# A change to a kernel

A Trainium2 kernel in raw Bass. Each change is traced through the code before it is run; then its result is given, and at the end why.

## The inputs

From the reference program:

~~~python
kernel_name = 'mk_gnn_resnorm_d4_gnn_r64_5759e9'
~~~

The reference program's inputs, by name, type and shape:

~~~text
x: float32 [100000, 32]
src: int32 [25000]
dst: int32 [25000]
edge_attr3_2x32: float32 [25000, 2, 32]
edge_attr_3: float32 [25000, 3]
edge_attr_32: float32 [25000, 32]
edge_weight: float32 [25000]
L0_gnn_w1: float32 [1, 64]
L0_gnn_b1: float32 [64]
L0_gnn_w2: float32 [64, 384]
L0_gnn_b2: float32 [384]
L2_gnn_W1: float32 [96, 64]
L2_gnn_b1: float32 [64]
L2_gnn_W2: float32 [64, 32]
L2_gnn_b2: float32 [32]
L3_gnn_W1: float32 [32, 32]
L3_gnn_b1: float32 [32]
L3_gnn_W2s: float32 [32, 64]
L3_gnn_b2s: float32 [64]
L3_gnn_W2d: float32 [32, 64]
L3_gnn_b2d: float32 [64]
L3_gnn_attn: float32 [1, 2, 32]
~~~

## The kernel

This version passes the check below. Parts that the changes do not touch are left out, as marked.

~~~python
from contextlib import ExitStack
from functools import partial
from math import pi, sqrt
import concourse.bass as bass
from concourse import mybir
N_NODES, FEAT = 100000, 32
N_EDGES = 25000
P = 128
T = -(-N_EDGES // P)
E_PAD = P * T
FULL = N_EDGES // T
EVEN = FULL // 16 * 16
PIECES = [(0, EVEN), (EVEN, FULL)]
REST = N_EDGES - FULL * T
LOG_LO = 7
HI = -(-(N_NODES >> LOG_LO) // 16) * 16
PAD_DST, PAD_NEXT = 131071, 131070
SKIP = 1 << 20
HID0, PATHS = 64, 384
HEADS, HF = 2, 64
EPS = 1e-5
BIG = 1e38
ONE_VAR, ONE_EPS = 1 / 1.5625, EPS / 1.5625
TWO_VAR, TWO_EPS = (1.5625 + EPS) / 1.5625, EPS ** 2 / 1.5625
THREE_VAR, THREE_EPS = (6.25 + 1.5625 * EPS + EPS ** 2) / 6.25, EPS ** 3 / 6.25
NEG_SLOPE = 0.2
ENDS = 8
FEW = 64
FEWEST = 60
FEW2 = 24
FEWEST2 = 22
FIRST_OUT = [12, 24]
TOP = -(-T // 8) * 8
SLOTS = 2
Y0, C1 = 0.5 / sqrt(pi), sqrt(3 / (4 * pi))
K1, K2 = C1 / sqrt(6), sqrt(3 / (8 * pi))
NORM0, NORM1 = sqrt(4 * pi) / sqrt(16), sqrt(4 * pi) * sqrt(3) / sqrt(32)
GATHER_CHUNK = 28
CHUNKS = T // GATHER_CHUNK
SHORT_AFTER = 5
HIST_UNITS = GATHER_CHUNK // 2
HIST_SLOTS = HIST_UNITS // 2
QUADS = T // 4
EARLY = CHUNKS - 1
WINDOW = GATHER_CHUNK + 2 * ENDS
CHUNK_QUADS = GATHER_CHUNK // 4
MSG = GATHER_CHUNK * FEAT
TABLE_PARTS = [CHUNKS, 1, 1, CHUNKS, CHUNKS + 1]
def parts_until(k):
    return sum(TABLE_PARTS[:k + 1])
D_ROWS = 60
D_CHUNKS = N_NODES // (P * D_ROWS)
D_TAIL = N_NODES - D_CHUNKS * P * D_ROWS
TAIL_P, TAIL_ROWS = D_TAIL // 4, 4
NODE_STEPS = 3
N_WEIGHT_LOADS = 20
UNIT_ROWS = 12
D_UNITS = D_ROWS // UNIT_ROWS
PLAIN = 2
X_SLOTS, XP_SLOTS = 2, 3
DST_FIRST = 1
COPIES_FIRST = (4, 2)
PAIRS_PER_COPY = 2
EW_SLOTS = 3
QUADS_AHEAD = 8
SLACK_PAIRS, PAIRS_CAP = 14, 84
# ... lines 67 to 72 stand in the diff
    ALU, ACT, AX = mybir.AluOpType, mybir.ActivationFunctionType, mybir.AxisListType.X
    with ExitStack() as ctx:
        def sb(name, shape, dt=f32):
            return ctx.enter_context(nc.sbuf_tensor(name, shape, dt))
        def sem(name):
            return ctx.enter_context(nc.semaphore(name))
        def dram(name, shape, dt=f32):
            return nc.dram_tensor(name, shape, dt).ap()
        pos_table = dram("pos_table", (HI * P, 1))
        x_pos = dram("x_pos", (N_NODES, FEAT + 1))
        ew_turned_rows = dram("ew_turned_rows", (T, P))
        edge_sums = dram("edge_sums", (E_PAD, FEAT))
        edge_sums2 = dram("edge_sums2", (E_PAD, FEAT))
        tables = [dram(f"table_{k}", (E_PAD, FEAT + 1 if k < 2 else FEAT)) for k in range(5)]
        A_dst = sb("A_dst", [P, T, FEAT])
        src_words = sb("A_src", [P, T * (FEAT + 1)])
        src_wide = src_words[:].rearrange("p (t f) -> p t f", f=FEAT + 1)
        A_src = src_wide[:, :, 0:FEAT]
        A_sum = sb("A_sum", [P, T, FEAT])
        def edge_rows(words, width):
            return words[:, 0:T * width].rearrange("p (t f) -> p t f", f=width)
        msg_words = sb("A_msg", [P, T * (FEAT + 1) + 4])
        tmp_words = sb("A_tmp", [P, T * (FEAT + 1)])
        A_msg, msg_wide = edge_rows(msg_words, FEAT), edge_rows(msg_words, FEAT + 1)
        A_tmp, tmp_wide = edge_rows(tmp_words, FEAT), edge_rows(tmp_words, FEAT + 1)
        work = sb("work", [P, T, HF])
        work_flat = work[:].rearrange("p t f -> p (t f)")
        tmp_flat = tmp_words[:, 0:T * FEAT]
        def flat(ap):
            return ap.rearrange("p a b -> p (a b)")
        def carver(of):
            at = [0]
            def carve(parts, *dims, dt=f32):
                n = 1
                for d in dims:
                    n *= d
                words = n if dt in (f32, i32) else n // 2
                view = of[0:parts, at[0]:at[0] + words]
                at[0] += words
                assert at[0] <= of.shape[1]
                if dt is not f32:
                    view = view.bitcast(dt)
                if len(dims) == 2:
                    view = view.rearrange("p (a b) -> p a b", b=dims[1])
                if len(dims) == 3:
                    view = view.rearrange("p (a b c) -> p a b c", b=dims[1], c=dims[2])
                return view
            return carve
        src_i = tmp_words[:, T * FEAT:T * (FEAT + 1)].bitcast(i32)
        dst_i = sb("dst_i", [P, T], i32)
        nxt_i = sb("nxt_i", [P, T], i32)
        pos_i = sb("pos_i", [P, T], i32)
        out_i = sb("out_i", [P, T], i32)
        ew = msg_words[:, T * FEAT:T * (FEAT + 1) + 4]
        dst_f = sb("dst_f", [P, T])
        is_last = sb("is_last", [P, T])
        not_last = sb("not_last", [P, T])
        same = sb("same", [P, T])
        same_pen = sb("same_pen", [P, T])
        in_first = sb("in_first", [P, T])
        in_first_pen = sb("in_first_pen", [P, T])
        in_final = sb("in_final", [P, T])
        joined_pen = sb("joined_pen", [P, ENDS])
        dinv = sb("dinv", [P, T])
        stat = sb("stat", [P, T])
        std = sb("std", [P, T])
        r3 = sb("r3", [P, T])
        small = sb("small", [P, 4, T])
        small2 = sb("small2", [P, 4, T])
        idx_short = nxt_i
        idx_next = sb("idx_next", [P, T], i32)
        out_short = sb("out_short", [P, T], i32)
        same_short, in_first_short, dinv_short = small[:, 1, :], small[:, 2, :], small[:, 3, :]
# ... lines 146 to 159 left out
        seam_shift = sb("seam_shift", [32, P])
        carry = sb("carry", [P, 32])
# ... lines 162 to 181 left out
        zero_hot = sb("zero_hot", [P, P], f16)
        all_banks = ctx.enter_context(nc.psum_tensor("bank", [P, 8, 512], f32))
        banks = [all_banks[:, b, :] for b in range(8)]
# ... lines 185 to 197 left out
        carry_ready, carry_turned = sem("carry_ready"), sem("carry_turned")
# ... lines 199 to 226 left out
        e_h, e_hT, e_v, e_vused = sem("e_h"), sem("e_hT"), sem("e_v"), sem("e_vused")
        a_cat, a_turned, a_catT, a_mm = sem("a_cat"), sem("a_turned"), sem("a_catT"), sem("a_mm")
        a_act, a_used = sem("a_act"), sem("a_used")
        quad_rows = [[sem(f"quad_rows_{k}_{s}") for s in range(SLOTS)] for k in (3, 4)]
# ... lines 231 to 269 left out
        kept, run, before, run_end, spare = cv(P, T), cv(P, T), cv(P, T), cv(P, T), cv(P, TOP)
# ... lines 271 to 274 left out
        idx_f, kept2, run2, flag2, row2 = (cv(P, FEW) for _ in range(5))
# ... lines 276 to 316 left out
        def bcast(ap, n):
            return ap.unsqueeze(len(ap.shape)).to_broadcast(list(ap.shape) + [n])
        def mid(ap, n):
            return ap.unsqueeze(1).to_broadcast([ap.shape[0], n, ap.shape[1]])
        main = "(p t) -> p t"
        main3 = "(p t) f -> p t f"
        def pipeline(eng, *steps, after={}, loop=False, head=0):
            lag = len(steps) - 1
            def turn(i, parity):
                for k, step in enumerate(steps):
                    if step is None or isinstance(i, int) and not 0 <= i - k < QUADS:
                        continue
                    step(i - k, (parity - k) % SLOTS)
            i = 0
            while i < QUADS + lag:
                end = min([t for t in after if t >= i] + [QUADS - 1]) + 1
                pairs = (end - i) // 2
                if loop and i > lag + head and i % 2 == 0 and pairs > 1:
                    with eng.Fori(i // 2, i // 2 + pairs) as pair:
                        turn(pair * 2, 0)
                        turn(pair * 2 + 1, 1)
                    i += 2 * pairs
                else:
                    turn(i, i % 2)
# ... lines 341 to 343 left out
        def chunk(a, c):
            return a[:, c] if isinstance(c, slice) else a[:, c * GATHER_CHUNK:(c + 1) * GATHER_CHUNK]
        END_QUADS = ENDS // 4
        SEAM_TURN = 2 * END_QUADS + 2
        def quad_of(turn):
            if isinstance(turn, int) and turn < END_QUADS:
                return QUADS - END_QUADS + turn
            return turn - END_QUADS
        LAST_PIECE = T - ENDS - 4
        LAST_PIECES = [*range(CHUNKS - 1), slice((CHUNKS - 1) * GATHER_CHUNK, LAST_PIECE), slice(LAST_PIECE, T)]
# ... lines 354 to 359 left out
        HOOKS = dict(soft_max=12, exp_scores=13, weights=13, exp_rows=14, normalise=15, turn=16, take_turned=17, product=18,
# ... lines 361 to 376 left out
        def staggered(*steps):
            for i in range(max(lag + times for _, lag, times in steps)):
# ... lines 379 to 406 left out
        def _(sp):
# ... lines 408 to 487 left out
            ahead = [1] + [last + 1 for _, last, _ in NODE_PAIRS[:2]] + [D_CHUNKS // 2]
# ... lines 489 to 538 left out
        def _(pool):
# ... lines 540 to 555 left out
            pool.memset(zero_hot[:], 0.0)
# ... lines 557 to 572 left out
            def gather(column, of, idx, limit, done, columns=range(T), keep=None):
                for t in columns:
# ... lines 575 to 595 left out
            def gather_dst(columns, keep):
                gather(lambda t: A_dst[:, t, :], x, dst_i, node_limit, lambda t: dst_rows[t // GATHER_CHUNK], columns,
# ... lines 598 to 616 left out
            def short_columns(move, done, columns, keep=None):
                for t in columns:
# ... lines 619 to 621 left out
                if columns.stop < FEWEST:
# ... lines 623 to 701 left out
        def _(act):
# ... lines 703 to 762 left out
            for _ in range(COPIES_FIRST[0]):
# ... lines 764 to 766 left out
            for _ in range(COPIES_FIRST[1]):
# ... lines 768 to 784 left out
            nc.scalar.copy(msg_wide[:, FEW:T, 0:FEAT], same[:, 0:1].unsqueeze(2).to_broadcast([P, T - FEW, FEAT])).then_inc(msg_cleared, 1)
# ... lines 786 to 790 left out
            def bring_rows(c, j, s, nr):
                slot, parts, u = unit_sizes(c, j)
                width = (nr // 4) * parts
                act.wait_ge(n_turned, u + (1 + SLOTS * D_UNITS))
                act.wait_ge(n_mm, u + 1)
                nc.scalar.copy(n_xT[:, s, 0:width], banks[s][:, 0:width]).then_inc(n_xt, 1)
# ... lines 797 to 806 left out
            def node_norms(c):
# ... lines 808 to 813 left out
                def node_square(half):
                    rows = slice(half * (n_rows // 2), (half + 1) * (n_rows // 2))
# ... lines 816 to 894 left out
            def exp_scores(c):
                act.wait_ge(exp_req, c + 1)
                at = slice(weights_until(c - 1), weights_until(c))
                nc.scalar.activation(pair_c[:, at, :], pair_c[:, at, :], ACT.Exp).then_inc(exp_done, 1)
            def exp_last_scores():
                act.wait_ge(exp_req, EARLY + 1)
                nc.scalar.activation(pair_c[:, 0:ENDS, :], pair_c[:, 0:ENDS, :], ACT.Exp)
                at = slice(weights_until(EARLY - 1), T)
                nc.scalar.activation(pair_c[:, at, :], pair_c[:, at, :], ACT.Exp).then_inc(exp_done, 1)
            def exp_rows(rows, n):
                act.wait_ge(w_ready, n)
                nc.scalar.activation(rows, rows, ACT.Exp).then_inc(w_exp, 1)
            def take_turned(width, n):
                act.wait_ge(msg_turned, n)
                if width > 512:
                    nc.scalar.copy(msgT[:, 512:width], banks[7][:, 0:width - 512])
                width = min(width, 512)
                nc.scalar.copy(msgT[:, 0:width], banks[6][:, 0:width]).then_inc(msg_T, 1)
            def take_product(columns, n):
                act.wait_ge(msg_mm, n)
                to = A_msg[:, columns, :].rearrange("p t f -> p (t f)")
                width = min(to.shape[1], 512)
                if to.shape[1] > 512:
                    nc.scalar.copy(to[:, 512:], banks[7][:, 0:to.shape[1] - 512])
                nc.scalar.copy(to[:, 0:width], banks[6][:, 0:width]).then_inc(msg_out, 1)
            def take_sums(c):
                act.wait_ge(msg_mm, c + 1)
                if c == 0:
                    act.wait_ge(run_ready, 1)
                elif c == 1:
                    act.wait_ge(first_sums, 1)
                else:
                    act.wait_ge(f_centered, done["norm"] - CHUNKS + c - 1)
                nc.scalar.copy(run_same[:, :, 1:], mid(same[:, columns_of(c)], FEAT))
                nc.scalar.copy(sums_rows[:, 16:], banks[7][:, 0:MSG - 512].rearrange("p (t f) -> p t f", f=FEAT))
                nc.scalar.copy(sums_rows[:, 0:16], banks[6][:].rearrange("p (t f) -> p t f", f=FEAT)).then_inc(msg_out, 1)
            def columns_of(c):
                return slice(c * GATHER_CHUNK, (c + 1) * GATHER_CHUNK)
            first, early = slice(0, ENDS), range(EARLY)
            square, take_root = norm_steps(A_dst, A_msg, LAST_ORDER)
            n_long_reg = act.value_load(n_long[0:1, 0:1], min_val=0, max_val=E_PAD)
            with act.If(n_long_reg > ENDS):
                act.sem_inc(msg_T, EARLY)
                act.sem_inc(msg_out, EARLY)
                pipeline(act, None, copy_turned3, slope)
                exp_all()
                exp_rows(chunk(work, EARLY), 1)
                take_turned(MSG, EARLY + 1)
                take_product(columns_of(EARLY), EARLY + 1)
                act.wait_ge(msg_turned, EARLY + 2)
                act.sem_inc(msg_T, 1)
                act.wait_ge(msg_mm, EARLY + 2)
                act.sem_inc(msg_out, 1)
                for c in early:
                    exp_rows(chunk(work, c), c + 2)
                    take_turned(MSG, EARLY + c + 3)
                    take_product(columns_of(c), EARLY + c + 3)
                in_turn(square, take_root)
            with act.Else():
                after, late = in_time([
                    ("exp_scores", exp_scores, early), ("exp_rows", lambda c: exp_rows(chunk(work, c), c + 1), early),
                    ("take_turned", lambda c: take_turned(MSG, c + 1), early),
                    ("take_product", take_sums, early),
                    ("square", lambda c: square(c - 1), early[1:]), ("root", lambda c: take_root(c - 1), early[1:])])
                pipeline(act, None, copy_turned3, slope, after=after)
                for part in late:
                    part()
                exp_last_scores()
                exp_rows(chunk(work, EARLY), EARLY + 1)
                exp_rows(first_rows, EARLY + 2)
                take_turned(MSG, EARLY + 1)
                take_product(columns_of(EARLY), EARLY + 1)
                take_turned(ENDS * FEAT, EARLY + 2)
                take_product(first, EARLY + 2)
                for i in (CHUNKS - 2, CHUNKS - 1):
                    square(i)
                    take_root(i)
                act.sem_inc(msg_T, EARLY)
                act.sem_inc(msg_out, EARLY)
        @block.tensor
# ... lines 975 to 987 stand in the diff
            for h in range(2):
                nc.tensor.matmul(banks[6 + h][:, 0:half], zero_hot[:], iota16[:, 0:half], start=True, stop=False)
            pe.sem_inc(onehots_used, HIST_SLOTS)
            for i in range(T // GATHER_CHUNK):
                for k in range(HIST_UNITS):
                    slot = k % HIST_SLOTS
                    pe.wait_ge(onehots_ready, i * HIST_UNITS + (k + 1))
                    pe.wait_ge(lo_ready, i * HIST_UNITS + (k + 1))
                    for j in range(2):
                        for h in range(2):
                            last = nc.tensor.matmul(banks[6 + h][:, 0:half], lo_hot[:, 2 * slot + j, :],
                                                    hi_hot[:, 2 * slot + j, h * half:(h + 1) * half],
                                                    start=False, stop=False)
                    last.then_inc(onehots_used, 1)
            for h in range(2):
                last = nc.tensor.matmul(banks[6 + h][:, 0:half], zero_hot[:], iota16[:, 0:half], start=False, stop=True)
            last.then_inc(counted, 1)
            pe.wait_ge(loaded_edges, 96)
            turn(banks[0][:, 0:P], ew[:, 0:P], P)
            turn(banks[1][0:T - P, 0:P], ew[:, P:T], P).then_inc(ew_turned, 1)
            pe.wait_ge(count_copied, 1)
            for h in range(2):
                of = node_count[:, h * half:(h + 1) * half]
                nc.tensor.matmul(banks[2 + h][:, 0:half], upto, of, start=True, stop=True)
                last = nc.tensor.matmul(banks[4 + h][:, 0:half], all_ones, of, start=True, stop=True)
            last.then_inc(summed, 1)
            pe.wait_ge(pos_f_ready, 1)
            for k in range(7):
                n = min(P, HI - k * P)
                last = turn(banks[4 + k // 4][0:n, (k % 4) * P:(k % 4 + 1) * P], pos_f[:, k * P:k * P + n], P)
            last.then_inc(pos_turned, 1)
            for k in range(2):
                pe.wait_ge(ends_ready, k + 1)
                nc.tensor.matmul(banks[6 + k][0:32, 0:P], ones[:], diag[:], start=True, stop=True).then_inc(ends_turned, 1)
            pe.wait_ge(ends_ready, 3)
            turn(banks[6][0:1, 0:P], end_col[:, 0:1], P).then_inc(ends_turned, 1)
            seam(1)
            seam(1)
            for k in range(2):
                pe.wait_ge(weights_folded, k + 1)
                nc.tensor.matmul(banks[4 + k][:, 0:P], nodes_t[:], nodes_w[:, 0:P], start=True, stop=True).then_inc(cw_done, 1)
            pe.sem_inc(radial_ready, PAIRS_DEEP)
            pe.wait_ge(pos_int, 1)
            def radial_pair(i):
                for slot in range(SLOTS):
                    u = i * 2 + slot
                    pe.wait_ge(hid_ready, u + (1 + PAIRS_DEEP))
                    pe.wait_ge(radial_used, u + 1)
                    for j in range(2):
                        last = nc.tensor.matmul(banks[2 * (u % PAIRS_DEEP) + j][:, 0:PATHS], hid_rows[:, u % PAIRS_DEEP, j * P:(j + 1) * P],
                                                w2_rows[:], start=True, stop=True)
                    last.then_inc(radial_ready, 1)
            for i in range(SHORT_AFTER * GATHER_CHUNK // 4):
                radial_pair(i)
            pe.wait_ge(count_ready, 1)
            turn(banks[6][0:1, P:2 * P], most_edges[:], P)
            turn(banks[6][0:1, 0:P], spare[:, 0:1], P).then_inc(count_turned, 1)
            for i in range(SHORT_AFTER * GATHER_CHUNK // 4, QUADS):
                radial_pair(i)
            seam(32)
            pe.sem_inc(n_mm, SLOTS)
            pe.sem_inc(n_turned, SLOTS * D_UNITS)
            def nodes(window, chunks):
                units = [(c, *unit) for c in chunks
                         for unit in node_units(c % SLOTS, D_ROWS if c < D_CHUNKS else TAIL_ROWS)]
                def turn_rows(c, j, s, nr):
                    slot, parts = c % SLOTS, P if c < D_CHUNKS else TAIL_P
                    if j == 0:
                        pe.wait_ge(n_loaded[slot], c // SLOTS * 16 + 16)
                    pe.wait_ge(n_xt, c * D_UNITS + (j + 1))
                    for k in range(nr // 4):
                        r = j * UNIT_ROWS + 4 * k
                        last = turn(banks[s][:, k * parts:(k + 1) * parts],
                                    n_x[0:parts, slot, r:r + 4, :].rearrange("p r f -> p (r f)"), parts)
                    last.then_inc(n_turned, 1)
                def products(i, c, j, s, nr):
                    parts, u = P if c < D_CHUNKS else TAIL_P, c * D_UNITS + j
                    pe.wait_ge(n_xt, u + (1 + SLOTS))
                    pe.wait_ge(n_bank, u + 1)
                    for k in range(nr // 4):
                        for w in range(2):
                            last = nc.tensor.matmul(node_products(i, w)[0:parts, k * P:(k + 1) * P],
                                                    n_xT[:, s, k * parts:(k + 1) * parts],
                                                    nodes_w[:, w * P:(w + 1) * P], start=True, stop=True)
                    last.then_inc(n_mm, 1)
                turn_rows(*units[0])
                for i, unit in enumerate(units):
                    if i + 1 < len(units):
                        turn_rows(*units[i + 1])
                    if i == NODE_DEEP - 1 and window:
                        pe.wait_ge(seam_taken, window)
                    products(i, *unit)
            for window, chunks in enumerate(NODE_CHUNKS):
                nodes(window, chunks)
                if window + 1 < len(NODE_CHUNKS):
                    seam(32)
                if window == 0:
                    pe.wait_ge(count_ready, 2)
                    turn(banks[6][0:1, 0:P], end_col[:, 0:1], P).then_inc(count_turned, 1)
            seam(32)
            pe.sem_inc(e_turned, SLOTS)
            pe.sem_inc(e_h, SLOTS)
            pe.sem_inc(e_v, SLOTS)
            def turn_cat(q, slot):
                pe.wait_ge(e_cat, q + 1)
                pe.wait_ge(e_catT, q + 1)
                for j in range(4):
                    last = turn(banks[slot][0:96, j * P:(j + 1) * P], cat[:, slot, j, :], P)
                last.then_inc(e_turned, 1)
            def first_product(q, slot):
                pe.wait_ge(e_catT, q + (1 + SLOTS))
                pe.wait_ge(e_hT, q + 1)
                nc.tensor.matmul(banks[2 + slot][0:HID0, :], mw1_rows[:], cat_rows[:, slot, :],
                                 start=True, stop=True).then_inc(e_h, 1)
            def second_product(q, slot):
                pe.wait_ge(e_hT, q + (1 + SLOTS))
                pe.wait_ge(e_vused, q * 4 + 4)
                for j in range(4):
# ... lines 1106 to 1111 stand in the diff
            pe.sem_inc(a_turned, SLOTS)
            pe.sem_inc(a_mm, SLOTS)
            pe.sem_inc(res_mm, SLOTS)
# ... lines 1115 to 1120 stand in the diff
            def project(q, slot):
                pe.wait_ge(a_catT, q + (1 + SLOTS))
                pe.wait_ge(a_act, q + 1)
                pe.wait_ge(a_used, q + 1)
                for j in range(4):
                    last = nc.tensor.matmul(banks[2 + slot][:, j * P:(j + 1) * P],
                                            cat3_rows[:, slot, j * P:(j + 1) * P], gw2_rows[:], start=True, stop=True)
                last.then_inc(a_mm, 1)
                pe.wait_ge(res_used, q + 1)
                for j in range(4):
                    last = nc.tensor.matmul(banks[4 + slot][:, j * FEAT:(j + 1) * FEAT],
                                            cat3_rows[:, slot, j * P:(j + 1) * P], gw3_rows[:], start=True, stop=True)
                last.then_inc(res_mm, 1)
            def turn_messages(first_column, n_quads, n):
                pe.wait_ge(msg_ready, n)
                if n > 1:
                    pe.wait_ge(msg_out, n - 1)
                for k in range(n_quads):
                    t = first_column + 4 * k
                    last = turn(banks[6 + k // 4][:, k % 4 * P:(k % 4 + 1) * P],
                                A_msg[:, t:t + 4, :].rearrange("p t f -> p (t f)"), P)
                last.then_inc(msg_turned, 1)
            def message_product(n_quads, n):
                pe.wait_ge(msg_T, n)
                for k in range(n_quads):
                    last = nc.tensor.matmul(banks[6 + k // 4][:, k % 4 * P:(k % 4 + 1) * P],
                                            msgT[:, k * P:(k + 1) * P], gw1[:], start=True, stop=True)
                last.then_inc(msg_mm, 1)
            early = range(EARLY)
            after, late = in_time([("turn", lambda c: turn_messages(c * GATHER_CHUNK, CHUNK_QUADS, c + 1), early),
                                   ("product", lambda c: message_product(CHUNK_QUADS, c + 1), early)])
            pipeline(pe, turn_cat3, project, after=after)
            for part in [*after.get(QUADS + 1, ()), *late]:
                part()
            for _ in range(4):
                seam(2)
            turn_messages(EARLY * GATHER_CHUNK, CHUNK_QUADS, EARLY + 1)
            message_product(CHUNK_QUADS, EARLY + 1)
            turn_messages(0, ENDS // 4, EARLY + 2)
            message_product(ENDS // 4, EARLY + 2)
            seam(32)
            for c in early:
                turn_messages(c * GATHER_CHUNK, CHUNK_QUADS, EARLY + c + 3)
                message_product(CHUNK_QUADS, EARLY + c + 3)
            seam(32)
        @block.vector
        def _(v):
            ends_reg = []
            count = {"norm": 0, "seq": 0, "root": 0, "square": 0, "ends": 0, "turned": 0, "carry": 0}
            def step(ins):
                count["seq"] += 1
                ins.then_inc(dve_seq, 1)
                v.wait_ge(dve_seq, count["seq"])
            def done(ins, s, n):
                ins.then_inc(s, 1)
                v.wait_ge(s, n)
            def tt(o, a, b, op):
                return v.tensor_tensor(out=o, in0=a, in1=b, op=op)
            def ts(o, a, s1, op0, s2=None, op1=None):
                if op1 is None:
                    return v.tensor_scalar(o, a, s1, None, op0)
                return v.tensor_scalar(o, a, s1, s2, op0, op1)
            def stt(o, a, s, b, op0, op1):
                return v.scalar_tensor_tensor(out=o, in0=a, scalar=s, in1=b, op0=op0, op1=op1)
            def total(o, a, op=ALU.add):
                return v.tensor_reduce(out=o, in_=a, axis=AX, op=op)
            def root(ins):
                count["root"] += 1
                done(ins, var_ready, count["root"])
                v.wait_ge(std_ready, count["root"])
                step(v.reciprocal(std[:], std[:]))
            def norm_steps(a, make, finish, squares=A_sum, order=range(CHUNKS), centered=False):
                base = count["norm"]
                count["norm"] += len(order)
                def center(i):
                    c = order[i]
                    if centered:
                        make(c).then_inc(f_centered, 1)
                        return
                    step(make(c))
                    step(total(chunk(stat, c), chunk(a, c)))
                    step(ts(chunk(stat, c), chunk(stat, c), -1.0 / FEAT, ALU.mult))
                    tt(chunk(a, c), chunk(a, c), bcast(chunk(stat, c), FEAT), ALU.add).then_inc(f_centered, 1)
                def variance(i):
                    c = order[i]
                    v.wait_ge(f_squared, base + i + 1)
                    total(chunk(stat, c), chunk(squares, c)).then_inc(f_var, 1)
                def scale(i):
                    c = order[i]
                    v.wait_ge(f_std, base + i + 1)
                    step(v.reciprocal(chunk(std, c), chunk(std, c)))
                    finish(c, tt(chunk(a, c), chunk(a, c), bcast(chunk(std, c), FEAT), ALU.mult))
                return center, variance, scale
            def norm(a, make, finish, centered=False):
                in_turn(*norm_steps(a, make, finish, centered=centered))
            def seam(to, width, state_row, carry_row, mask, op0, op1, first, back=False, columns=None):
                e = 0 if back else to.shape[1] - 1
                count["ends"] += 1
                done(v.tensor_copy(end_col[:, 0:width], to[:, e, :]), ends_ready, count["ends"])
                v.wait_ge(ends_turned, count["ends"])
                w = slice(0, width)
                flip = slice(None, None, -1) if back else slice(None)
                step(v.tensor_tensor_scan(out=seam_state[w, flip], data0=rows[w, state_row, flip],
                                          data1=banks[6][w, 0:P][:, flip], initial=first, op0=op0, op1=op1))
                edge = P - 1 if back else 0
                step(v.memset(seam_shift[w, edge:edge + 1], first))
                count["carry"] += 1
                if back:
                    ins = tt(seam_shift[w, 0:P - 1], seam_state[w, 1:P], rows[w, carry_row, 0:P - 1], op0)
                else:
# ... lines 1231 to 1237 stand in the diff
                    step(last)
                def add_carry_few(at):
                    by_mask = carried[:, :, w]
                    step(tt(by_mask, bcast(mask[:, at], width), mid(carry[:, w], ENDS), op0))
                    step(tt(to[:, at, :], to[:, at, :], by_mask, op1))
                if columns:
                    return (add_carry_few if columns.stop - columns.start == ENDS else add_carry)(columns)
                columns = to.shape[1]
                before_it = dict(count)
                with v.If(ends_reg[0] > ENDS):
                    add_carry(slice(0, columns))
                    v.sem_inc(dve_seq, 1)
                count.update(before_it)
                with v.Else():
                    add_carry_few(slice(columns - ENDS, columns) if back else slice(0, ENDS))
            def scan(to, of, mask, op0, op1, first, back=False):
                flip = slice(None, None, -1) if back else slice(None)
                for f in range(of.shape[2]):
                    last = v.tensor_tensor_scan(out=to[:, flip, f], data0=mask[:, 0:of.shape[1]][:, flip], data1=of[:, flip, f],
                                                initial=first, op0=op0, op1=op1)
                return last
            def sums(to, of):
                step(scan(to, of, same, ALU.mult, ALU.add, 0.0))
                seam(to, of.shape[2], 0, 1, in_first, ALU.mult, ALU.add, 0.0)
            def maxima(to, of):
                step(scan(to, of, same_pen, ALU.add, ALU.max, -BIG))
                seam(to, of.shape[2], 2, 3, in_first_pen, ALU.add, ALU.max, -BIG)
            def spread(to, of, tmp, seams_passed=0):
                step(tt(tmp[:], of[:], bcast(is_last[:], of.shape[2]), ALU.mult))
                step(scan(to, tmp, not_last, ALU.mult, ALU.add, 0.0, back=True))
                if seams_passed:
                    v.wait_ge(carry_turned, seams_passed)
                seam(to, of.shape[2], 4, 5, in_final, ALU.mult, ALU.add, 0.0, back=True)
            v.memset(A_dst[:], 0.0).then_inc(gather_ok, 1)
            v.wait_ge(pads_ready, 2)
            v.wait_ge(consts_ready, 1)
            v.wait_ge(loaded_dst, 96)
            step(v.tensor_copy(dst_f[:], dst_i[:]))
            step(v.tensor_copy(stat[:], nxt_i[:]))
            step(tt(is_last[:], dst_f[:], stat[:], ALU.not_equal))
            step(ts(row_base[:], edge_no[:, 0:1], -1.0, ALU.add))
            step(ts(nxt_i[:], dst_i[:], LOG_LO, ALU.arith_shift_right))
            step(v.tensor_copy(hi_digit, nxt_i[:]))
            step(ts(nxt_i[:], dst_i[:], P - 1, ALU.bitwise_and))
            v.tensor_copy(lo_digit, nxt_i[:])
            done(ts(minus_lo, nxt_i[:], -1.0, ALU.mult), digits_ready, 1)
            for i in range(T // GATHER_CHUNK):
                for k in range(HIST_UNITS):
                    slot = k % HIST_SLOTS
                    v.wait_ge(onehots_used, i * HIST_UNITS + (k + 1))
                    t = [bass.ds(i * GATHER_CHUNK + (2 * k + j), 1) for j in range(2)]
                    ts(lo_hot[:, 2 * slot, :], iota16[:, 0:P], lo_digit[:, t[0]], ALU.is_equal)
                    ts(hi_hot[:, 2 * slot, :], iota16, hi_digit[:, t[0]], ALU.is_equal)
                    ts(hi_hot[:, 2 * slot + 1, :], iota16, hi_digit[:, t[1]], ALU.is_equal).then_inc(onehots_ready, 1)
            halves = [slice(h * HI // 2, (h + 1) * HI // 2) for h in range(2)]
            v.wait_ge(counted, 1)
            v.memset(pos_spare, 1.0)
            v.tensor_copy(node_count[:, halves[0]], banks[6][:, 0:HI // 2])
            done(v.tensor_copy(node_count[:, halves[1]], banks[7][:, 0:HI // 2]), count_copied, 1)
            v.wait_ge(summed, 1)
            for h, at in enumerate(halves):
                before_h = pos_run[:, at.start - 1:at.start] if h else 0.0
                step(v.tensor_tensor_scan(out=pos_run[:, at], data0=pos_spare[:, at], data1=banks[4 + h][:, 0:HI // 2],
                                          initial=before_h, op0=ALU.mult, op1=ALU.add))
            step(ts(pos_spare, node_count, 0.0, ALU.is_equal, float(SKIP), ALU.mult))
            for h, at in enumerate(halves):
                step(tt(pos_run[:, at], pos_run[:, at], banks[4 + h][:, 0:HI // 2], ALU.subtract))
                step(tt(pos_run[:, at], pos_run[:, at], banks[2 + h][:, 0:HI // 2], ALU.add))
            done(stt(pos_f, pos_run, -1.0, pos_spare, ALU.add, ALU.add), pos_f_ready, 1)
            v.wait_ge(pos_turned, 1)
            v.tensor_copy(pos_t[:, 0:4, :].rearrange("p k l -> p (k l)"), banks[4][:, :])
            v.tensor_copy(pos_t[:, 4:6, :].rearrange("p k l -> p (k l)"), banks[5][:, 0:2 * P])
            done(v.tensor_copy(pos_t[0:HI - 6 * P, 6, :], banks[5][0:HI - 6 * P, 2 * P:3 * P]), pos_int, 1)
# ... lines 1311 to 1345 left out
            degree, everywhere, one = (a[:].unsqueeze(2) for a in (r3, stat, dinv))
# ... lines 1347 to 1374 left out
            d = slice(32, 64)
# ... lines 1376 to 1379 left out
            for k in range(4):
                q = slice(32 * k, 32 * k + 32)
# ... lines 1382 to 1389 left out
            for w, n in ((gw1, P), (gw3, HF + 1)):
# ... lines 1391 to 1394 left out
                else:
                    for k in range(4):
                        q = slice(32 * k, 32 * k + 32)
# ... lines 1398 to 1402 left out
            def scan1(to, of, mask, back=False):
                flip = slice(None, None, -1) if back else slice(None)
                return v.tensor_tensor_scan(out=to[:, flip], data0=mask[:, flip], data1=of[:, flip], initial=0.0,
                                            op0=ALU.mult, op1=ALU.add)
            def make_short():
# ... lines 1408 to 1447 left out
                def take_top(r):
                    at = slice(8 * r, 8 * r + 8)
# ... lines 1450 to 1464 left out
                own = slice(0, T)
# ... lines 1466 to 1492 left out
            for c in range(CHUNKS):
                v.wait_ge(src_rows[c], 16 * GATHER_CHUNK)
                cols = slice(c * GATHER_CHUNK, (c + 1) * GATHER_CHUNK)
                vec_in = A_src[:, cols, 8:32].rearrange("p t (v i) -> p t v i", i=3)
                n3 = unit[:, cols, 0:3].unsqueeze(2).to_broadcast([P, GATHER_CHUNK, 8, 3])
# ... lines 1498 to 1512 left out
                for i in range(GATHER_CHUNK // 4):
                    for slot in range(SLOTS):
# ... lines 1515 to 1521 left out
                        tt(to[:, :, 0:256].rearrange("p j (a b) -> p j a b", b=16),
                           two[:, :, 0:256].rearrange("p j (a b) -> p j a b", b=16),
                           ff[:, at, :].unsqueeze(2).to_broadcast([P, 2, 16, 16]), ALU.mult)
                        for j in range(2):
                            rows_j = g5_words[:, bass.ds(t_in + j, 1), 0:48].rearrange("p a (i b) -> p (a i) b", b=16)
                            last = tt(to[:, j, 256:640].rearrange("p (u i b) -> p u i b", i=3, b=16),
                                      two[:, j, 256:384].rearrange("p (u b) -> p u b", b=16).unsqueeze(2)
                                      .to_broadcast([P, 8, 3, 16]),
                                      rows_j.unsqueeze(1).to_broadcast([P, 8, 3, 16]), ALU.mult)
# ... lines 1531 to 1536 left out
                n_first = unit[:, cols, 0:3].unsqueeze(2).to_broadcast([P, GATHER_CHUNK, 8, 3])
# ... lines 1538 to 1559 left out
            def node_chunk(c):
# ... lines 1561 to 1576 left out
                halves = [slice(half * (n_rows // 2), (half + 1) * (n_rows // 2)) for half in range(2)]
# ... lines 1578 to 1592 left out
            def first_hop(width):
                a_sum, by = A_sum[:, 0:width, :], bcast(dinv_short[:, 0:width], FEAT)
                step(scan(a_sum, msg_wide[:, 0:width, 0:FEAT], same_short, ALU.mult, ALU.add, 0.0))
                seam(a_sum, FEAT, 0, 1, in_first_short, ALU.mult, ALU.add, 0.0)
                head, rest = slice(0, FIRST_OUT[0]), slice(FIRST_OUT[0], width)
# ... lines 1598 to 1600 left out
                tt(tmp_wide[:, 0:width, 0:FEAT], a_sum, by, ALU.mult)
# ... lines 1602 to 1605 left out
            def second_list():
# ... lines 1607 to 1626 left out
                for r in range(FEW2 // 8):
                    at = slice(8 * r, 8 * r + 8)
# ... lines 1629 to 1636 left out
                few = slice(0, FEW2)
# ... lines 1638 to 1667 left out
            def use_second_list():
                few = slice(0, FEW2)
# ... lines 1670 to 1674 left out
            def second_hop(width, to_table):
                acc, by = A_tmp[:, 0:width, :], bcast(dinv2[:, 0:width], FEAT)
                v.tensor_copy(idx2[:, 0:width], msg_wide[:, 0:width, FEAT].bitcast(i32))
                step(scan(acc, msg_wide[:, 0:width, 0:FEAT], same2, ALU.mult, ALU.add, 0.0))
                if width == FEW2:
                    v.memset(A_msg[:, 0:width, :], 0.0).then_inc(gather_ok, 1)
# ... lines 1681 to 1684 left out
                if width == T:
                    v.wait_ge(table_stored, 16 * parts_until(2))
                    v.memset(A_msg[:, 0:width, :], 0.0).then_inc(gather_ok, 1)
            def third_hop(width):
                acc, msg, by = A_tmp[:, 0:width, :], A_msg[:, 0:width, :], bcast(dinv2[:, 0:width], FEAT)
# ... lines 1690 to 1713 left out
            for name in ("ends", "carry"):
# ... lines 1715 to 1728 left out
            for k, hop in ((1, lambda width: second_hop(width, A_msg[:] if width == T else A_msg[:, FEW:FEW + FEW2, :])),
# ... lines 1730 to 1780 left out
            def bring_rows(turn, slot):
                q = quad_of(turn)
                v.wait_ge(e_turned, turn + 1)
                v.tensor_copy(cat[:, slot, :, 32:64], quad(A_sum, q))
                v.tensor_copy(cat[:, slot, :, 64:96], quad(A_tmp, q))
                v.wait_ge(quad_rows[0][slot], turn * 32 + (64 - 32 * slot))
                tt(cat[:, slot, :, 0:32], quad(A_src, q), bcast(r1[:, bass.ds(q * 4, 4)], FEAT), ALU.mult).then_inc(e_cat, 1)
            def take(turn, slot):
                q = quad_of(turn)
                starts = isinstance(turn, int) and turn in (0, END_QUADS)
                rows_q = A_src[:, bass.ds(q * 4, 4), :]
                tt(rows_q, rows_q, bcast(r3[:, bass.ds(q * 4, 4)], FEAT), ALU.mult)
                v.wait_ge(e_v, turn + (1 + SLOTS))
                for j in range(4):
# ... lines 1795 to 1802 left out
                    done(ins, e_vused, turn * 4 + (j + 1 + 4 * SLOTS))
            def join_ends():
                last = slice(T - ENDS, T)
                step(tt(carried[:], bcast(joined_pen[:], FEAT), mid(A_sum[:, T - ENDS - 1, :], ENDS), ALU.add))
                step(tt(A_sum[:, last, :], A_sum[:, last, :], carried[:], ALU.max))
            def pass_seam():
                count["ends"] += 1
                count["carry"] += 1
# ... lines 1811 to 1821 left out
            with v.If(ends_reg[0] > ENDS):
                def pass_early():
                    pass_seam()
                    v.wait_ge(carry_turned, count["carry"])
                pipeline(v, bring_rows, None, None, take, after={SEAM_TURN: [pass_early]}, loop=True, head=END_QUADS)
                join_ends()
                seam(*maxima_seam, columns=slice(0, T))
# ... lines 1829 to 1831 left out
            with v.Else():
                after = {SEAM_TURN: [lambda: seam(*maxima_seam, columns=slice(0, ENDS))]}
# ... lines 1834 to 1849 left out
            spread(A_sum, A_dst, A_msg, count["carry"])
# ... lines 1851 to 1890 left out
            def normalise(rows, columns, sums_to, n):
# ... lines 1892 to 1895 left out
                tt(A_msg[:, columns, :], rows[:, :, 0:FEAT], rows[:, :, FEAT:HF], ALU.add).then_inc(msg_ready, 1)
            def add_up(columns, n):
                v.wait_ge(msg_out, n)
                for f in range(FEAT):
                    so_far = A_sum[:, columns.start - 1, f:f + 1] if columns.start else 0.0
                    last = v.tensor_tensor_scan(out=A_sum[:, columns, f], data0=same[:, columns], data1=A_msg[:, columns, f],
# ... lines 1902 to 1912 left out
            def columns_of(c):
                return slice(c * GATHER_CHUNK, (c + 1) * GATHER_CHUNK)
# ... lines 1915 to 1933 left out
            def ends_spread(of, first_last):
# ... lines 1935 to 1938 left out
                seam(both, HEADS, 4, 5, in_final[:, T - 2 * ENDS - n:T], ALU.mult, ALU.add, 0.0, back=True,
                     columns=slice(ENDS + n, 2 * ENDS + n))
                return both
            def last_weights():
# ... lines 1943 to 1945 left out
                seam(pair_b, HEADS, 2, 3, in_first_pen, ALU.add, ALU.max, -BIG, columns=slice(0, ENDS))
# ... lines 1947 to 1953 left out
                seam(pair_d, HEADS, 0, 1, in_first, ALU.mult, ALU.add, 0.0, columns=slice(0, ENDS))
# ... lines 1955 to 1962 left out
            first, early, by_chunk = slice(0, ENDS), range(EARLY), []
# ... lines 1964 to 1969 left out
            with v.If(long_reg > ENDS):
# ... lines 1971 to 1974 left out
                seam(pair_b, HEADS, 2, 3, in_first_pen, ALU.add, ALU.max, -BIG, columns=slice(0, T))
                def spread_all(to, of, tmp):
                    step(tt(tmp[:], of[:], bcast(is_last[:], HEADS), ALU.mult))
                    step(scan(to, tmp, not_last, ALU.mult, ALU.add, 0.0, back=True))
                    seam(to, HEADS, 4, 5, in_final, ALU.mult, ALU.add, 0.0, back=True, columns=slice(0, T))
# ... lines 1980 to 1983 left out
                seam(pair_b, HEADS, 0, 1, in_first, ALU.mult, ALU.add, 0.0, columns=slice(0, T))
# ... lines 1985 to 1988 left out
                for n, c in enumerate((EARLY, *early)):
# ... lines 1990 to 1992 left out
                    if c == EARLY:
# ... lines 1994 to 1997 left out
                        v.wait_ge(carry_turned, count["carry"])
# ... lines 1999 to 2001 left out
                seam(*message_seam, columns=slice(0, T))
                in_turn(center, variance, scale)
            count.update(before_it)
            with v.Else():
# ... lines 2006 to 2022 left out
                seam(*message_seam, columns=slice(0, ENDS))
# ... lines 2024 to 2029 left out
                v.wait_ge(carry_turned, count["carry"])
# ... lines 2031 to 2046 left out
~~~

## The check

Each version is built for the chip and then run in the instruction-level simulator with its race detector on. The run must end, and the outputs must be finite and agree with the reference within bounds. A version can fail by a data race, a semaphore race, a deadlock, NaN or inf, wrong values, a read of memory that it has not written, or a refusal by the build. The simulator fills memory that was never written with NaN and refuses most reads of bytes that still belong to an earlier tile.

## Change 1, to the kernel above

~~~diff
--- before.py
+++ after.py
@@ -67,6 +67,7 @@
 SLACK_HOTS = 30
 PAIRS_DEEP = 3
 NODE_DEEP, NODE_LAG = 3, 2
+EDGE_IDLE = 4
 def gnn_kernel(nc, x, src, dst, r_feat, rel, edge_attr, edge_weight, w1, b1, w2, b2,
                m_w1, m_b1, m_w2, m_b2, g_w1, g_b1, g_w2s, g_b2s, g_w2d, g_b2d, attn, out):
     f32, i32, f16 = mybir.dt.float32, mybir.dt.int32, mybir.dt.float16
@@ -975,13 +976,18 @@
         def _(pe):
             def turn(out_ap, in_ap, n):
                 return nc.tensor.transpose(out_ap, in_ap, ident[0:n, 0:n])
+            def idle_turns(bank, columns, n):
+                width = columns.stop - columns.start
+                for _ in range(n):
+                    nc.tensor.matmul(bank[:, columns], zero_hot[:],
+                                     zero_hot[:].unsqueeze(1).to_broadcast([P, width // P, P]), start=True, stop=True)
             seams = {"n": 0}
             def seam(width):
                 seams["n"] += 1
                 pe.wait_ge(ends_ready, 3 + seams["n"])
                 turn(banks[6][0:width, 0:P], end_col[:, 0:width], P).then_inc(ends_turned, 1)
                 pe.wait_ge(carry_ready, seams["n"])
-                turn(banks[7][:, 0:width], seam_shift[0:width, :], width).then_inc(carry_turned, 1)
+                turn(banks[6][:, P:P + width], seam_shift[0:width, :], width).then_inc(carry_turned, 1)
             pe.wait_ge(consts_ready, 1)
             half = HI // 2
             pe.wait_ge(digits_ready, 1)
@@ -1106,6 +1112,7 @@
                     last = nc.tensor.matmul(banks[4 + slot][:, j * FEAT:(j + 1) * FEAT],
                                             hid2_rows[:, slot, j * P:(j + 1) * P], mw2_rows[:], start=True, stop=True)
                 last.then_inc(e_v, 1)
+                idle_turns(banks[7], slice(0, 4 * P), EDGE_IDLE)
             pipeline(pe, turn_cat, first_product, second_product, after={SEAM_TURN: [lambda: seam(32)]})
             seam(32)
             seam(32)
@@ -1115,6 +1122,7 @@
             def turn_cat3(q, slot):
                 pe.wait_ge(a_cat, q + 1)
                 pe.wait_ge(a_catT, q + 1)
+                idle_turns(banks[slot], slice(0, 4 * P), EDGE_IDLE)
                 for j in range(4):
                     last = turn(banks[slot][0:HF + 1, j * P:(j + 1) * P], cat3[:, slot, j, :], P)
                 last.then_inc(a_turned, 1)
@@ -1231,7 +1239,7 @@
                     ins = tt(seam_shift[w, 1:P], seam_state[w, 0:P - 1], rows[w, carry_row, 1:P], op0)
                 done(ins, carry_ready, count["carry"])
                 v.wait_ge(carry_turned, count["carry"])
-                step(v.tensor_copy(carry[:, w], banks[7][:, w]))
+                step(v.tensor_copy(carry[:, w], banks[6][:, P:P + width]))
                 def add_carry(at):
                     for f in range(width):
                         last = stt(to[:, at, f], mask[:, at], carry[:, f:f + 1], to[:, at, f], op0, op1)
~~~

### Trace

1. Hunks in order.
   - `EDGE_IDLE = 4` is new.
   - `idle_turns(bank, columns, n)` is new: n matmuls with `zero_hot` as stationary operand and a repeated `zero_hot` as moving operand, `start=True, stop=True`.
   - PE `seam` moves the carry transpose from `banks[7][:, 0:width]` to `banks[6][:, P:P + width]`.
   - `second_product` gains four idle matmuls on bank 7, columns 0:512, after the `e_v` increment.
   - `turn_cat3` gains four on `banks[slot]`, columns 0:512, before its transposes.
   - DVE `seam` copies the carry from `banks[6][:, P:P + width]`.

2. Operands. For `slice(0, 4 * P)`, width is 512 and width // P is 4. The moving view is [128, 4, 128] with step 0 on the middle dimension, so 512 elements; the output is 512 fp32, 2048 bytes, exactly one bank. Both inputs are f16 with the partition dimension first. `zero_hot` has its own `sb` allocation, `pool.memset(zero_hot[:], 0.0)` writes it, and the histogram matmuls already read it after `consts_ready`. Does the 3-D moving view fit a 2-D output? Element counts match; the builder's shape test is not printed, so a small doubt stays.

3. Seam, width 32. PE writes `banks[6][0:32, 0:128]` and increments `ends_turned`. DVE scans that region inside `step`, which waits for completion, then sets `carry_ready`. Only then does PE write `banks[6][:, 128:160]`. Can this collide with the scan's read? No: `pe.wait_ge(carry_ready, seams["n"])` follows the finished scan. DVE waits `carry_turned`, then copies columns 128:160, the same bytes at both ends. Widths 1 and 2 give 128:129 and 128:130, inside the bank.

4. Next write to bank 6 after the carry copy. For a second seam, PE waits on `ends_ready`, raised by DVE after the copy's `step`. The passed seams write without a consumer and follow in DVE order. The edge stage writes no other bank-6 data between seams.

5. Node windows. Three-deep, two-bank products beside transposes in banks 0 and 1 suggest banks 2 to 7, though `node_products` is left out. At i = 2, windows after the first wait on `seam_taken`; window 0 relies on `n_bank` and its omitted increment. That protection formerly had to cover a DVE read of bank 7 and now one of bank 6, both in the last product pair if the mapping is as inferred. The window-0 count transpose into bank 6 waits `count_ready` 2; that increment's line is omitted, and the mask scheme puts it with the second list, after the first hop's seam.

6. Count transposes. `most_edges` goes to `banks[6][0:1, P:2 * P]`, overlapping the new carry columns. Could `seam(32)` overwrite it unread? The same seam first writes columns 0:128 of that same bank after `ends_ready`, so the count's reader must already be finished for bank safety. The two results are consumed before the hop's seam.

7. Message stage. A 28-column chunk has 7 quads: k = 0 to 3 in bank 6, 4 to 6 in bank 7. `turn_messages` after the four width-2 seams, and after `seam(32)`, thus writes both banks, so a `msg_ready` protecting the old carry read also protects the new one. The two-quad call touches bank 6 alone, but a full product on PE precedes it rather than a seam. Before `seam(32)`, ACT reads bank 6 in `take_product(first, EARLY + 2)`; the end transpose already required that read to be over.

8. Idle work on bank 7. Turn q = 0 runs after `e_hT` and `e_vused`; a middle turn such as 40 and the last, QUADS - 1, are identical. `take` reads bank 4 + slot, turns use 0 and 1, the first product 2 and 3. Does DVE still read a carry there when the seam fires at SEAM_TURN = 6? It now reads bank 6, so different banks. Earlier readers of bank 7 had to finish before the preceding `seam(32)`, which used to write it. Later message transposes are on PE too, and the Trainium skill's TensorE page says MATMULs start and complete in program order.

9. Idle work on `banks[slot]`. With two initial credits, `pe.wait_ge(a_catT, q + 1)` means copies through q - 2 are done: q = 0 uses a credit; q = 2 needs 3, so copy 0 is done; q = 40 needs 41, so copy 38 is done. Slot reuse is every second q, so the bank has no reader. The idle matmuls now cover partitions 65:128 as well, but the ACT reader is the same one. The real transposes follow on PE and overwrite rows 0:65 before `a_turned`. Zeros cannot leak: those transposes overwrite all that ACT reads, and no accumulation group is open in these banks.

10. Semaphores. Idle matmuls increment nothing, and `e_v` stays on the fourth real product, so no wait target moves and no cycle appears.

11. Weighing. The riskiest new access is bank 7 in the edge stage against the seam's carry read; the move to bank 6 at both ends closes it. What remains are omitted increments around seams and acceptance of the broadcast view. The forecast is a pass.

Verdict before the run: it passes the check (chance of passing: 87 in 100).

### Result

The version passed the check. It also gave the right result on a Trainium2 chip.

## Why change 1 passed

A near version failed with a data race:

~~~text
PsumBankConflict: PSUM bank conflict (core 0): DVE READ(bank) and the earlier PE WRITE(bank) both use PSUM bank 4, partitions 0-31, and nothing orders them: the earlier instruction is PE instruction #1238 and engine DVE is only synchronized with PE instructions through #1233.
Prior Instruction I-7768 :  PE Matmult out=[dt.float32@bank_set+2176:[[4096, 128], [1, 384]]] in=[dt.float16@zero_hot_set:[[128, 128], [0, 3], [1, 128]], dt.float16@zero_hot_set:[[128, 128], [1, 128]]] start_tensor_calc=True stop_tensor_calc=True tile_size=(128, 128) tile_position=(0, 0) 
[cut]
~~~

From that version to this one:

~~~diff
--- before.py
+++ after.py
@@ -68,5 +68,5 @@
 PAIRS_DEEP = 3
 NODE_DEEP, NODE_LAG = 3, 2
-EDGE_IDLE = 5
+EDGE_IDLE = 4
 def gnn_kernel(nc, x, src, dst, r_feat, rel, edge_attr, edge_weight, w1, b1, w2, b2,
                m_w1, m_b1, m_w2, m_b2, g_w1, g_b1, g_w2s, g_b2s, g_w2d, g_b2d, attn, out):
@@ -988,5 +988,5 @@
                 turn(banks[6][0:width, 0:P], end_col[:, 0:width], P).then_inc(ends_turned, 1)
                 pe.wait_ge(carry_ready, seams["n"])
-                turn(banks[7][:, 0:width], seam_shift[0:width, :], width).then_inc(carry_turned, 1)
+                turn(banks[6][:, P:P + width], seam_shift[0:width, :], width).then_inc(carry_turned, 1)
             pe.wait_ge(consts_ready, 1)
             half = HI // 2
@@ -1113,5 +1113,5 @@
                                             hid2_rows[:, slot, j * P:(j + 1) * P], mw2_rows[:], start=True, stop=True)
                 last.then_inc(e_v, 1)
-                idle_turns(banks[4 + slot], slice(P, 4 * P), EDGE_IDLE)
+                idle_turns(banks[7], slice(0, 4 * P), EDGE_IDLE)
             pipeline(pe, turn_cat, first_product, second_product, after={SEAM_TURN: [lambda: seam(32)]})
             seam(32)
@@ -1123,4 +1123,5 @@
                 pe.wait_ge(a_cat, q + 1)
                 pe.wait_ge(a_catT, q + 1)
+                idle_turns(banks[slot], slice(0, 4 * P), EDGE_IDLE)
                 for j in range(4):
                     last = turn(banks[slot][0:HF + 1, j * P:(j + 1) * P], cat3[:, slot, j, :], P)
@@ -1139,5 +1140,4 @@
                                             cat3_rows[:, slot, j * P:(j + 1) * P], gw3_rows[:], start=True, stop=True)
                 last.then_inc(res_mm, 1)
-                idle_turns(banks[4 + slot], slice(P, 4 * P), EDGE_IDLE)
             def turn_messages(first_column, n_quads, n):
                 pe.wait_ge(msg_ready, n)
@@ -1240,5 +1240,5 @@
                 done(ins, carry_ready, count["carry"])
                 v.wait_ge(carry_turned, count["carry"])
-                step(v.tensor_copy(carry[:, w], banks[7][:, w]))
+                step(v.tensor_copy(carry[:, w], banks[6][:, P:P + width]))
                 def add_carry(at):
                     for f in range(width):
~~~

The easiest place to break is `second_product`. Its idle matmuls follow `last.then_inc(e_v, 1)`, so DVE's `take` may pass `v.wait_ge(e_v, turn + (1 + SLOTS))` and read the product while they still write. `idle_turns(banks[7], slice(0, 4 * P), EDGE_IDLE)` keeps them out of banks 4 and 5. Both ends of the carry moved to `banks[6][:, P:P + width]`, so the seam at SEAM_TURN no longer has DVE copy from bank 7. The printed lines do not show that this move was needed: the next `turn_cat` on PE waits for an `e_cat` that DVE's `bring_rows` raises after the seam.

The near version wrote `banks[4 + slot]`, columns P to 4P. The message shows that write: offset 2176 = 4 * 512 + 128, 384 wide, bank 4. DVE is ordered only through #1233 and the conflict is #1238, five later, which equals that version's `EDGE_IDLE = 5`. #1233 is likely the matmul carrying `e_v`; `project` had the same form after `res_mm`, and the message does not name the function.

In `turn_cat3` the idle matmuls follow `pe.wait_ge(a_catT, q + 1)` and precede the transposes carrying `a_turned`, so no reader has been released. The deciding rule, from the message and the Trainium skill's PSUM page, is that different columns of one bank and quadrant still collide.

The trace in hindsight. The forecast was right. Step 8 decided it, with step 3 for the moved carry and step 9 for `turn_cat3`. Step 8 did not say outright that writes after the `e_v` increment are unordered with `take`, though it placed the product in bank 4 + slot and the idle work elsewhere. Step 11 ranked the seam's carry read as the riskiest access; no run shown tests that, and the `e_cat` wait appears to order that read already, so the larger risk was the one step 8 left unsaid. Recounted: one bank is 512 fp32, SEAM_TURN is 6, a chunk has 7 quads, and q = 40 needs 41, so copies through 38. Steps 4, 5 and 6 rested partly on left-out lines: `pass_seam`, `node_products`, the `n_bank` and `count_ready` increments. The pass settles, for the checker, that the broadcast view in step 2 is accepted and that the node and count traffic on bank 6 is ordered.

To carry over. When filler matmuls are added after the increment that releases a PSUM bank's reader, check that no other engine reads or writes the bank and quadrant they target without being ordered with them, since disjoint columns do not help. If another value is moved to free that bank, check the writer, the reader and the new bank's other users.
